# A change to a kernel

A Trainium2 kernel in Tile. Each change is traced through the code before it is run; then its result is given, and at the end why.

## The inputs

From the reference program:

~~~python
kernel_name = 'mk_cond_resid_d2_seqx_r2_135c8f'
~~~

The reference program's inputs, by name, type and shape:

~~~text
x: float32 [64, 128, 2048]
itok_B_0_15: int32 [64]
itok_B_78_3631: int32 [64]
L0_cond_weights: float32 [16, 128, 128]
L1_cond_log_dt: float32 [128]
L1_cond_C: float32 [128, 64, 2]
L1_cond_log_A_real: float32 [128, 64]
L1_cond_A_imag: float32 [128, 64]
L1_cond_D: float32 [128]
~~~

## The kernel

This version passes the check below.

~~~python
import math
from contextlib import ExitStack
import numpy as np
import concourse.bass as bass
import concourse.tile as tile
from concourse import mybir
from concourse._compat import with_exitstack
from concourse.masks import make_identity
F32 = mybir.dt.float32
I32 = mybir.dt.int32
AF = mybir.ActivationFunctionType
ALU = mybir.AluOpType
PSUM = bass.MemoryType.PSUM
DRAM = bass.MemoryType.DRAM
P = 128
MAGIC = 12582912.0
MAGIC12 = 3072.0
TWO_PI = 6.283185
INV_2PI = 1.0 / (2.0 * math.pi)
INV_2PI_HI = round(INV_2PI * 2**14) / 2**14
INV_2PI_LO = INV_2PI - INV_2PI_HI
LN2_HI = round(math.log(2.0) * 2**14) / 2**14
LN2_LO = math.log(2.0) - LN2_HI
LOG2E = 1.0 / math.log(2.0)
DRE, FHI, FLO, PHI = range(4)
AMP, NAMPX, LR, LI = range(4)
NPAR = 4
Q = 128
SEGS = (1024, 1024)
TP = 4
ATAN = [
    c / (4 * math.pi)
    for c in (
        0.9999993329,
        -0.3332985605,
        0.1994653599,
        -0.1390853351,
        0.0964200441,
        -0.0559098861,
        0.0218612288,
        -0.0040540580,
    )
]
def _weave(*chains):
    chains = list(chains)
    while chains:
        for chain in list(chains):
            if chain in chains and next(chain, chain) is chain:
                chains = [c for c in chains if c is not chain]
            yield
def _exp(V, out, x, k, ki):
    V.tensor_scalar(x, x, -87.0, 88.0, ALU.max, ALU.min)
    yield
    V.tensor_scalar(k, x, LOG2E, MAGIC, ALU.mult, ALU.add)
    yield
    V.tensor_scalar(k, k, MAGIC, None, ALU.subtract)
    yield
    V.scalar_tensor_tensor(x, k, -LN2_HI, x, ALU.mult, ALU.add)
    yield
    V.scalar_tensor_tensor(x, k, -LN2_LO, x, ALU.mult, ALU.add)
    yield
    V.tensor_scalar(out, x, 1.0 / math.factorial(8), None, ALU.mult)
    yield
    V.tensor_scalar(ki, k, 127.0, float(2**23), ALU.add, ALU.mult)
    for d in range(7, 0, -1):
        V.scalar_tensor_tensor(out, out, 1.0 / math.factorial(d), x, ALU.add, ALU.mult)
        yield
    V.scalar_tensor_tensor(out, out, 1.0, ki.bitcast(F32), ALU.add, ALU.mult)
    yield
class _Parameters:
    def __init__(self, nc, pool, psp, wk, ident, log_dt, c_in, log_a_real, a_imag):
        self.nc, self.V, self.psp, self.wk, self.ident = nc, nc.vector, psp, wk, ident
        N = self.N = a_imag.shape[1]
        self.pool = pool
        self.logs = self.new("logs", N + 1)
        nc.scalar.dma_start(self.logs[:, 0:1], log_dt.rearrange("(h o) -> h o", o=1))
        nc.scalar.dma_start(self.logs[:, 1 : N + 1], log_a_real)
        self.aim = self.new("aim")
        nc.scalar.dma_start(self.aim, a_imag)
        self.cc = pool.tile([P, N, 2], F32, tag="cc", name="cc")
        nc.scalar.dma_start(self.cc, c_in)
        self.exps = self.new("exps", N + 1)
        self.dre, self.dim = self.new("dre"), self.new("dim")
        self.fhi, self.flo = self.new("fhi"), self.new("flo")
        self.turns = pool.tile([P, 2, 2, N], F32, tag="turns", name="turns")
        self.trig = pool.tile([P, 2, 2, N], F32, tag="trig", name="trig")
        self.half = self.new("half")
        self.em, self.mag, self.den = self.new("em"), self.new("mag"), self.new("den")
        self.ar, self.ai = self.new("ar"), self.new("ai")
        self.gr, self.gi = self.new("gr"), self.new("gi")
        self.phi = pool.tile([P, 2, N], F32, tag="phi", name="phi")
        self.turn1 = pool.tile([P, 2, N], F32, tag="turn1", name="turn1")
    def new(self, name, n=None, dtype=F32):
        return self.pool.tile([P, n or self.N], dtype, tag=name, name=name)
    def rates(self):
        N, V = self.N, self.V
        yield from _exp(V, self.exps, self.logs, self.new("xl_k", N + 1), self.new("xl_ki", N + 1, I32))
        dt = self.exps[:, 0:1]
        V.tensor_scalar(self.dim, self.aim, dt, None, ALU.mult)
        yield
        V.tensor_scalar(self.dre, self.exps[:, 1 : N + 1], dt, -1.0, ALU.mult, ALU.mult)
        yield
    def frequencies(self):
        V, dim, fhi, flo, turns = self.V, self.dim, self.fhi, self.flo, self.turns
        hi, lo = self.new("hi"), self.new("lo")
        tk = self.pool.tile([P, 2, self.N], F32, tag="tk", name="tk")
        V.tensor_scalar(lo, dim, 4097.0, None, ALU.mult)
        yield
        V.tensor_scalar(fhi, dim, INV_2PI, MAGIC12, ALU.mult, ALU.add)
        V.tensor_tensor(hi, lo, dim, ALU.subtract)
        yield
        V.tensor_scalar(fhi, fhi, MAGIC12, None, ALU.subtract)
        V.tensor_tensor(hi, lo, hi, ALU.subtract)
        yield
        V.tensor_scalar(turns[:, 0, 0, :], fhi, 1.0, None, ALU.mult)
        V.tensor_scalar(turns[:, 0, 1, :], fhi, float(Q), None, ALU.mult)
        V.tensor_tensor(lo, dim, hi, ALU.subtract)
        yield
        V.scalar_tensor_tensor(flo, hi, INV_2PI_HI, fhi, ALU.mult, ALU.subtract)
        V.tensor_scalar(tk, turns[:, 0], MAGIC, MAGIC, ALU.add, ALU.subtract)
        yield
        V.scalar_tensor_tensor(flo, lo, INV_2PI_HI, flo, ALU.mult, ALU.add)
        V.tensor_tensor(turns[:, 0], turns[:, 0], tk, ALU.subtract)
        yield
        V.scalar_tensor_tensor(flo, dim, INV_2PI_LO, flo, ALU.mult, ALU.add)
        yield
        for i, steps in enumerate((1.0, float(Q))):
            V.scalar_tensor_tensor(turns[:, 0, i, :], flo, steps, turns[:, 0, i, :], ALU.mult, ALU.add)
        yield
        V.tensor_scalar(tk, turns[:, 0], MAGIC, MAGIC, ALU.add, ALU.subtract)
        yield
        V.tensor_tensor(turns[:, 0], turns[:, 0], tk, ALU.subtract)
        yield
        V.tensor_scalar(turns[:, 1], turns[:, 0], 0.25, None, ALU.add)
        yield
        V.tensor_scalar(tk, turns[:, 1], MAGIC, MAGIC, ALU.add, ALU.subtract)
        yield
        V.tensor_tensor(turns[:, 1], turns[:, 1], tk, ALU.subtract)
        yield
    def sines(self):
        self.nc.scalar.activation(self.trig, self.turns, AF.Sin, scale=TWO_PI)
        self.nc.scalar.activation(self.half, self.turns[:, 0, 0, :], AF.Sin, scale=TWO_PI / 2)
    def decays(self):
        V, x, em = self.V, self.new("x"), self.em
        V.tensor_scalar(x, self.dre, -32.0, 1.0 / 64, ALU.max, ALU.mult)
        yield
        V.tensor_scalar(em, x, 1.0 / math.factorial(9), None, ALU.mult)
        yield
        for d in range(8, 0, -1):
            V.scalar_tensor_tensor(em, em, 1.0 / math.factorial(d), x, ALU.add, ALU.mult)
            yield
        for _ in range(6):
            V.scalar_tensor_tensor(em, em, 2.0, em, ALU.add, ALU.mult)
            yield
    def inverse(self):
        V, are, aim = self.V, self.exps[:, 1 : self.N + 1], self.aim
        big, tmp, ar, ai, den = self.new("big"), self.new("tmp0"), self.ar, self.ai, self.den
        V.scalar_tensor_tensor(big, aim, -1.0, aim, ALU.mult, ALU.max)
        yield
        V.tensor_tensor(big, big, are, ALU.max)
        yield
        V.reciprocal(big, big)
        yield
        V.scalar_tensor_tensor(ar, are, -1.0, big, ALU.mult, ALU.mult)
        V.tensor_tensor(ai, aim, big, ALU.mult)
        yield
        V.tensor_tensor(den, ar, ar, ALU.mult)
        V.tensor_tensor(tmp, ai, ai, ALU.mult)
        yield
        V.tensor_tensor(den, den, tmp, ALU.add)
        yield
        V.reciprocal(den, den)
        yield
        V.tensor_tensor(den, den, big, ALU.mult)
        yield
    def decay_of_chunk(self):
        arg = self.new("arg")
        self.V.tensor_scalar(arg, self.dre, float(Q), None, ALU.mult)
        yield
        yield from _exp(self.V, self.mag, arg, self.new("xm_k"), self.new("xm_ki", None, I32))
    def gains(self):
        V, trig, half, em = self.V, self.trig, self.half, self.em
        zr, zi, nr, ni = self.new("zr"), self.new("zi"), self.new("nr"), self.new("ni")
        t1, t2, gr, gi = self.new("t1"), self.new("t2"), self.gr, self.gi
        V.tensor_tensor(half, half, half, ALU.mult)
        V.tensor_tensor(zr, em, trig[:, 1, 0, :], ALU.mult)
        V.scalar_tensor_tensor(zi, em, 1.0, trig[:, 0, 0, :], ALU.add, ALU.mult)
        V.scalar_tensor_tensor(zr, half, -2.0, zr, ALU.mult, ALU.add)
        cr, ci = self.cc[:, :, 0], self.cc[:, :, 1]
        V.tensor_tensor(t1, ci, zi, ALU.mult)
        V.tensor_tensor(ni, cr, zi, ALU.mult)
        V.tensor_tensor(nr, cr, zr, ALU.mult)
        V.tensor_tensor(t2, ci, zr, ALU.mult)
        V.tensor_tensor(nr, nr, t1, ALU.subtract)
        V.tensor_tensor(ni, ni, t2, ALU.add)
        V.tensor_tensor(gr, nr, self.ar, ALU.mult)
        V.tensor_tensor(t2, nr, self.ai, ALU.mult)
        V.tensor_tensor(t1, ni, self.ai, ALU.mult)
        V.tensor_tensor(gi, ni, self.ar, ALU.mult)
        V.tensor_tensor(gr, gr, t1, ALU.add)
        V.tensor_tensor(gi, gi, t2, ALU.subtract)
        V.tensor_tensor(gr, gr, self.den, ALU.mult)
        V.tensor_tensor(gi, gi, self.den, ALU.mult)
        yield
    def phases(self):
        V, gr, gi, phi = self.V, self.gr, self.gi, self.phi[:, 0, :]
        a, b, z, zz = self.new("a"), self.new("b"), self.new("z"), self.new("zz")
        sw, neg = self.new("sw"), self.new("neg")
        V.scalar_tensor_tensor(a, gr, -1.0, gr, ALU.mult, ALU.max)
        V.scalar_tensor_tensor(b, gi, -1.0, gi, ALU.mult, ALU.max)
        yield
        V.tensor_tensor(z, a, b, ALU.max)
        V.tensor_tensor(sw, b, a, ALU.is_gt)
        yield
        V.tensor_scalar(z, z, 1e-30, None, ALU.max)
        V.tensor_tensor(a, a, b, ALU.min)
        yield
        V.reciprocal(z, z)
        yield
        V.tensor_tensor(z, z, a, ALU.mult)
        yield
        V.tensor_tensor(zz, z, z, ALU.mult)
        V.tensor_scalar(neg, gr, 0.0, None, ALU.is_lt)
        yield
        V.tensor_scalar(phi, zz, ATAN[7], None, ALU.mult)
        yield
        for d in range(6, 0, -1):
            V.scalar_tensor_tensor(phi, phi, ATAN[d], zz, ALU.add, ALU.mult)
            yield
        V.scalar_tensor_tensor(phi, phi, ATAN[0], z, ALU.add, ALU.mult)
        yield
        for mirror, at in ((sw, 0.125), (neg, 0.25)):
            V.tensor_scalar(a, phi, -2.0, at, ALU.mult, ALU.add)
            yield
            V.tensor_tensor(a, a, mirror, ALU.mult)
            yield
            V.tensor_tensor(phi, phi, a, ALU.add)
            yield
        V.tensor_scalar(a, gi, 0.0, -2.0, ALU.is_lt, ALU.mult)
        yield
        V.scalar_tensor_tensor(phi, a, 1.0, phi, ALU.add, ALU.mult)
        yield
        V.tensor_scalar(self.phi[:, 1, :], phi, 0.25, None, ALU.add)
        yield
    def phase_sines(self):
        self.nc.scalar.activation(self.turn1, self.phi, AF.Sin, scale=TWO_PI)
    def sizes(self):
        V, gr, gi = self.V, self.gr, self.gi
        sin, cos = self.turn1[:, 0, :], self.turn1[:, 1, :]
        self.wr, self.wi = self.new("wr"), self.new("wi")
        p, q, self.amp = self.new("p"), self.new("q"), self.new("amp")
        V.tensor_tensor(p, sin, sin, ALU.mult)
        V.tensor_tensor(q, sin, cos, ALU.mult)
        yield
        V.tensor_scalar(p, p, -4.0, 2.0, ALU.mult, ALU.add)
        V.scalar_tensor_tensor(q, q, 4.0, gi, ALU.mult, ALU.mult)
        yield
        V.tensor_tensor(p, p, gr, ALU.mult)
        yield
        V.tensor_tensor(self.amp, p, q, ALU.add)
        yield
        V.tensor_tensor(self.wr, self.amp, cos, ALU.mult)
        V.scalar_tensor_tensor(self.wi, self.amp, -1.0, sin, ALU.mult, ALU.mult)
        yield
    def steps_of_chunk(self):
        self.lr, self.li = self.new("lr"), self.new("li")
        self.V.tensor_tensor(self.lr, self.mag, self.trig[:, 1, 1, :], ALU.mult)
        self.V.tensor_tensor(self.li, self.mag, self.trig[:, 0, 1, :], ALU.mult)
        yield
    def spread(self, name, *rows):
        N, V = self.N, self.V
        out = self.pool.tile([P, 4, 2, N], F32, tag=name, name=name)
        for i, (src, scale) in enumerate(rows):
            V.tensor_scalar(out[:, i], src.unsqueeze(1).to_broadcast([P, 2, N]), scale, None, ALU.mult)
        return out
    def lay(self, name, rows, n, to, swapped=None):
        ps = self.psp.tile([P, 4, P], F32, tag="tr", name=name, bufs=2)
        for k in range(n):
            self.nc.tensor.transpose(ps[:, k, :], rows[:, k].rearrange("p a n -> p (a n)"), self.ident)
        for f in range(2):
            lanes = slice(f * self.N, (f + 1) * self.N)
            got = ps[lanes, 0:n, :].rearrange("p k (j f d) -> p f k j d", f=2, d=2)
            self.V.tensor_copy(to(lanes, f, n), got[:, f])
            if swapped is not None:
                self.V.tensor_copy(to(lanes, f, n)[:, swapped], got[:, 1 - f, swapped])
    def row(self, table, r0):
        return lambda lanes, f, n: table[lanes, r0 : r0 + n, :].rearrange("p k (j d) -> p k j d", d=2)
    def weight(self, lanes, f, n):
        return self.wk[lanes, 0:n, :, f].rearrange("p k (j d) -> p k j d", d=2)
@with_exitstack
def cond_resid_ssm_kernel(
    ctx: ExitStack,
    tc: tile.TileContext,
    x: bass.AP,
    cond: bass.AP,
    length: bass.AP,
    weights: bass.AP,
    log_dt: bass.AP,
    c_in: bass.AP,
    log_a_real: bass.AP,
    a_imag: bass.AP,
    d_in: bass.AP,
    out: bass.AP,
):
    nc = tc.nc
    ctx.enter_context(tc.manual_schedule())
    B, C, L = x.shape
    S = weights.shape[0]
    N = a_imag.shape[1]
    NS = len(SEGS)
    SL = SEGS[0]
    HL = SL // 2
    KK = HL // Q
    NQ = 2 * KK
    BK = 512
    NP = C // 2
    GP = 8 // KK
    NG = NP // GP
    CG = 2 * GP
    NT = NP // TP
    NE = Q + 1
    KP = 2 * Q
    assert sum(SEGS) == L and set(SEGS) == {SL} and KK == 4
    assert C == P == Q and B == P // 2 and N == P // 2 and TP * Q == BK
    I8 = mybir.dt.uint8
    const = ctx.enter_context(tc.tile_pool(name="const", bufs=1))
    tab = ctx.enter_context(tc.tile_pool(name="tab", bufs=1))
    big = ctx.enter_context(tc.tile_pool(name="big", bufs=10))
    s0 = ctx.enter_context(tc.tile_pool(name="s0", bufs=4))
    dram = ctx.enter_context(tc.tile_pool(name="dram", bufs=1, space=DRAM))
    psp = ctx.enter_context(tc.tile_pool(name="psp", bufs=1, space=PSUM))
    scr = [dram.tile([P, C, HL], F32, tag=f"scr{s}", name=f"scr{s}") for s in range(NS)]
    kpad = dram.tile([C, KP], F32, tag="kpad", name="kpad")
    btd = dram.tile([NG, P, GP * 4 * N], F32, tag="btd", name="btd")
    carry = dram.tile([NP, P, 2, B], F32, tag="carry", name="carry")
    ci = const.tile([1, B], I32, tag="ci", name="ci")
    wres = const.tile([P, S, C], F32, tag="wres", name="wres")
    ident = const.tile([P, P], F32, tag="ident", name="ident")
    ptab = const.tile([P, NPAR, NP], F32, tag="ptab", name="ptab")
    mask = const.tile([P, NS, HL], I8, tag="mask", name="mask")
    xbs, w1s = {}, {}
    BT = 2
    QB = SL // BK
    AHEAD = 9
    WAHEAD = 3
    def fetch(s, n):
        xbs[s, n] = big.tile([P, BT, SL], F32, tag="x", name=f"xb_{s}_{n}")
        src = x[n * BT : (n + 1) * BT, :, s * SL : (s + 1) * SL]
        nc.sync.dma_start(xbs[s, n], src.rearrange("b c t -> c b t"))
    def weigh(s, b):
        w1s[s, b] = s0.tile([P, C], F32, tag="w1", name=f"w1_{s}_{b}")
        at = nc.values_load(
            ci[:, b : b + 1],
            engines=(mybir.EngineType.Pool,),
            min_val=0,
            max_val=S - 1,
            skip_runtime_bounds_check_because="it is clamped above",
        )
        nc.gpsimd.tensor_copy(w1s[s, b], wres[:, bass.ds(at, 1), :].rearrange("p s d -> p (s d)"))
    def project(s, b, q, ps, n_banks=1):
        n, r = divmod(b, BT)
        own = xbs[s, n][:, r, :]
        for k in range(n_banks):
            cols = slice((q + k) * BK, (q + k + 1) * BK)
            nc.tensor.matmul(ps[:, k], w1s[s, b], own[:, cols], start=True, stop=True)
        cols = slice(q * BK, (q + n_banks) * BK)
        nc.scalar.copy(own[:, cols], ps.rearrange("p k t -> p (k t)"))
        if q + n_banks == QB:
            to = scr[s].rearrange("(f b) c t -> b c f t", f=2)[b]
            nc.scalar.dma_start(to, own.rearrange("c (f t) -> c f t", f=2))
            del w1s[s, b]
            if r == BT - 1:
                del xbs[s, n]
    def batch0(b):
        if b % BT == 0 and b // BT + AHEAD < B // BT:
            fetch(0, b // BT + AHEAD)
        if b + WAHEAD < B:
            weigh(0, b + WAHEAD)
        project(0, b, 0, psp.tile([P, QB, BK], F32, tag="y", name=f"p0_0_{b}", bufs=2), QB)
    V = nc.vector
    es = [tab.tile([P, TP, 2, NE], F32, tag=f"e{g}", name=f"e_{g}") for g in range(NT)]
    def par_of(row, g, i):
        return gtab[:, row, g * TP + i : g * TP + i + 1]
    def exps(g):
        for i in range(TP):
            nc.scalar.activation(es[g][:, i, 0, :], steps, AF.Exp, scale=par_of(DRE, g, i))
    early = tc.tile_pool(name="early", bufs=1)
    earlies = early.__enter__()
    gtab = earlies.tile([P, NPAR, NP], F32, tag="gtab", name="gtab")
    wk = earlies.tile([P, 2, NP, 2], F32, tag="wk", name="wk")
    drow = earlies.tile([2, NP], F32, tag="drow", name="drow")
    quarter = earlies.tile([P, 1], F32, tag="quarter", name="quarter")
    steps = earlies.tile([P, NE], F32, tag="steps", name="steps")
    with tc.tile_pool(name="setup", bufs=1) as setup:
        craw = setup.tile([1, B], I32, tag="craw", name="craw")
        nc.scalar.dma_start(craw, cond.rearrange("(o b) -> o b", o=1))
        nc.sync.dma_start(wres, weights.rearrange("s c d -> c s d"))
        par = _Parameters(nc, setup, psp, wk, ident, log_dt, c_in, log_a_real, a_imag)
        make_identity(nc, ident)
        for n in range(AHEAD):
            fetch(0, n)
        cf = setup.tile([1, B], F32, tag="cf", name="cf")
        ck = setup.tile([1, B], F32, tag="ck", name="ck")
        V.memset(quarter, math.pi / 2)
        V.memset(wk, 0.0)
        zero = setup.tile([P, Q], F32, tag="zero", name="zero")
        V.memset(zero, 0.0)
        V.tensor_copy(cf, craw)
        V.tensor_scalar(ck, cf, 0.0, float(S), ALU.is_lt, ALU.mult)
        V.tensor_tensor(cf, cf, ck, ALU.add)
        V.tensor_scalar(cf, cf, 0.0, float(S - 1), ALU.max, ALU.min)
        V.tensor_copy(ci, cf)
        V.tensor_tensor(wres, wres, ident.unsqueeze(1).to_broadcast([P, S, C]), ALU.add)
        for b in range(WAHEAD):
            weigh(0, b)
        li = setup.tile([P, 1], I32, tag="li", name="li")
        with nc.allow_non_contiguous_dma(reason="128 gains and 64 lengths"):
            nc.scalar.dma_start(
                drow.rearrange("c (j d) -> c j d", d=2), d_in.rearrange("(j c d) -> c j d", c=2, d=2)
            )
            for f in range(2):
                nc.scalar.dma_start(li[f * B : (f + 1) * B, :], length.rearrange("(b o) -> b o", o=1))
        nc.scalar.dma_start(kpad[:, Q:KP], zero)
        stepi = setup.tile([P, NE], I32, tag="stepi", name="stepi")
        ti = setup.tile([P, HL], I32, tag="ti", name="ti")
        nc.gpsimd.iota(stepi, [[-1, NE]], base=Q, channel_multiplier=0)
        nc.gpsimd.iota(ti, [[1, HL]], base=0, channel_multiplier=0)
        def run(chain, n=None):
            for _ in chain if n is None else zip(range(n), chain):
                pass
        lf = setup.tile([P, 1], F32, tag="lf", name="lf")
        tf = setup.tile([P, HL], F32, tag="tf", name="tf")
        def masks():
            V.tensor_scalar(drow, drow, 1.0, None, ALU.add)
            V.tensor_copy(lf, li)
            V.tensor_copy(steps, stepi)
            yield
            V.tensor_copy(tf, ti)
            yield
            V.tensor_scalar(tf[B:P], tf[B:P], float(HL), None, ALU.add)
            yield
            for s in range(NS):
                if s:
                    V.tensor_scalar(tf, tf, float(SL), None, ALU.add)
                    yield
                V.tensor_scalar(mask[:, s, :], tf, lf, None, ALU.is_lt)
                yield
        run(par.rates())
        freq = par.frequencies()
        others = _weave(par.decays(), par.decay_of_chunk(), par.inverse())
        run(_weave(freq, others), 32)
        run(freq)
        rows = par.spread("rows1", (par.dre, 1.0), (par.fhi, 1.0), (par.flo, 1.0))
        run(others, 12)
        for b in range(3):
            batch0(b)
        par.sines()
        run(others)
        batch0(3)
        par.lay("ppar_1", rows, 3, par.row(gtab, DRE))
        run(par.gains())
        phases = _weave(par.phases(), masks(), par.steps_of_chunk())
        for b in range(4, 10):
            batch0(b)
            run(phases, 12)
            if b >= 6:
                exps(b - 6)
        run(phases)
        rows = par.spread("rows2", (par.phi[:, 0, :], 1.0))
        par.phase_sines()
        par.lay("ppar_2", rows, 1, par.row(gtab, PHI))
        run(par.sizes())
        batch0(10)
        rows = par.spread("rows3", (par.amp, 1.0), (par.amp, -1.0), (par.lr, 1.0), (par.li, 1.0))
        batch0(11)
        par.lay("ppar_3", rows, 4, par.row(ptab, AMP), swapped=1)
        rows = par.spread("rows4", (par.wr, 1.0), (par.wi, 1.0))
        par.lay("ppar_4", rows, 2, par.weight)
    ts, ks = {}, {}
    tmp = tc.tile_pool(name="tmp", bufs=1)
    tmps = tmp.__enter__()
    def angles(g):
        t = ts[g] = tmps.tile([P, 2, TP, NE], F32, tag="t", name=f"t_{g}", bufs=4)
        a, r = t[:, 0], t[:, 1]
        for i in range(TP):
            V.tensor_scalar(a[:, i, :], steps, par_of(FHI, g, i), None, ALU.mult)
            yield
        V.tensor_scalar(r, a, MAGIC, MAGIC, ALU.add, ALU.subtract)
        yield
        V.tensor_tensor(a, a, r, ALU.subtract)
        yield
        for i in range(TP):
            V.tensor_scalar(r[:, i, :], steps, par_of(FLO, g, i), par_of(PHI, g, i), ALU.mult, ALU.add)
            yield
        V.tensor_tensor(a, a, r, ALU.add)
        yield
        V.tensor_scalar(r, a, MAGIC, MAGIC, ALU.add, ALU.subtract)
        yield
        V.tensor_tensor(a, a, r, ALU.subtract)
        yield
        V.scalar_tensor_tensor(r, a, -1.0, a, ALU.mult, ALU.max)
        later(2, sines, g)
        if g % 4 == 3 and g + 1 < NT:
            for k in range(4):
                later(2 + (k + 1) // 2, exps, g + 1 + k)
        yield
    def sines(g):
        nc.scalar.activation(ts[g][:, 0], ts[g][:, 0], AF.Sin, scale=TWO_PI)
        nc.scalar.activation(ts[g][:, 1], ts[g][:, 1], AF.Sin, bias=quarter, scale=-TWO_PI)
    def products(g):
        V.tensor_tensor(es[g][:, :, 1, :], ts[g][:, 0], es[g][:, :, 0, :], ALU.mult)
        yield
        V.tensor_tensor(es[g][:, :, 0, :], ts[g][:, 1], es[g][:, :, 0, :], ALU.mult)
        del ts[g]
        for lag, step in ((3, lags), (4, keep_lags), (6, gain_lags), (8, store_lags)):
            later(lag, step, g)
        yield
    def lags(g):
        pk = ks[g] = psp.tile([2, TP, Q], F32, tag="tr", name=f"pk_{g}", bufs=2)
        for i in range(TP):
            for part in range(2):
                w = wk[:, part, g * TP + i, :]
                nc.tensor.matmul(pk[:, i, :], w, es[g][:, i, part, 1:NE], start=(part == 0), stop=(part == 1))
    def keep_lags(g):
        krow = tmps.tile([2, TP, Q], F32, tag="krow", name=f"krow_{g}", bufs=3)
        nc.scalar.copy(krow, ks[g])
        ks[g] = krow
    def gain_lags(g):
        last = ks[g][:, :, Q - 1]
        V.tensor_tensor(last, last, drow[:, g * TP : (g + 1) * TP], ALU.add)
    def store_lags(g):
        h0 = 2 * g * TP
        nc.gpsimd.dma_start(kpad[h0 : h0 + 2 * TP, 0:Q].rearrange("(p c) q -> c p q", c=2), ks.pop(g))
    SPAN = 28
    pieces = [(s, b, q) for s in range(1, NS) for b in range(B) for q in range(QB)]
    FILL = 12
    begun = told = done = 0
    def due(i):
        return min(len(pieces), FILL + (len(pieces) - FILL) * (i + 1) // SPAN)
    def some(n):
        nonlocal done
        for s, b, q in pieces[done : done + n]:
            weights_for(done + WAHEAD * QB + 1)
            project(s, b, q, psp.tile([P, 1, BK], F32, tag="tr", name=f"p0_{s}_{b}_{q}", bufs=2))
            done += 1
    def fetches(n):
        nonlocal begun
        while begun < min(n + BT * QB, len(pieces)):
            fetch(pieces[begun][0], pieces[begun][1] // BT)
            begun += BT * QB
    def weights_for(n):
        nonlocal told
        while told < min(n, len(pieces)):
            weigh(*pieces[told][:2])
            told += QB
    plan = {}
    def later(lag, step, g):
        plan.setdefault(now + lag, []).append((step, g))
    def tables():
        for g in range(NT + 2):
            if g < NT:
                yield from angles(g)
            elif g > NT:
                yield from [None] * 12
            if g >= 2:
                yield from products(g - 2)
    making = tables()
    for now in range(12, B + 9):
        if now < B:
            batch0(now)
        for step, g in plan.pop(now, ()):
            step(g)
        for _ in range(6):
            next(making, None)
        if now == 60:
            fetches(FILL)
    assert not plan and next(making, None) is None
    tmp.__exit__(None, None, None)
    early.__exit__(None, None, None)
    s1 = ctx.enter_context(tc.tile_pool(name="s1", bufs=2))
    xs, us, ss, bts, tts, ys = {}, {}, {}, {}, {}, {}
    half = [slice(0, B), slice(B, P)]
    NI = NS * NG
    def seg(i):
        return divmod(i, NG)
    def load(i):
        s, g = seg(i)
        xs[i] = big.tile([P, CG, HL], F32, tag="x", name=f"x_{i}")
        nc.sync.dma_start(xs[i], scr[s][:, g * CG : (g + 1) * CG, :])
    def toeplitz(i):
        s, g = seg(i)
        tts[i] = s1.tile([P, CG, Q], F32, tag="tt", name=f"tt_{i}")
        row = kpad[g * CG : (g + 1) * CG, :]
        nc.gpsimd.dma_start(tts[i], bass.AP(row.tensor, row.offset, [[1, P], [KP, CG], [1, Q]]))
    def input_weights(i):
        s, g = seg(i)
        bts[i] = s1.tile([P, GP, 4, N], F32, tag="bt", name=f"bt_{i}")
        if s > 0:
            nc.sync.dma_start(bts[i].rearrange("p d k m -> p (d k m)"), btd[g])
            return
        pb = psp.tile([P, GP, 4, N], F32, tag="tr", name=f"pb_{i}", bufs=2)
        for d in range(GP):
            pair = g * GP + d
            for part in range(2):
                to = pb[:, d, part : 4 - part : 3 - 2 * part, :]
                nc.tensor.transpose(to, es[pair // TP][:, pair % TP, part, 1:NE], ident)
        nc.scalar.copy(bts[i], pb)
    def keep_weights(i):
        s, g = seg(i)
        if s == 0 and NS > 1:
            nc.sync.dma_start(btd[g], bts[i].rearrange("p d k m -> p (d k m)"))
    def channel(n):
        return n % 2 * 2 + n // 2
    def turn(i, n):
        c = channel(n)
        u = s1.tile([P, KK, P], F32, tag="u", name=f"u_{i}_{n}", bufs=CG + 2)
        tr = psp.tile([P, KK, P], F32, tag="tr", name=f"tr_{i}_{n}", bufs=2)
        for k in range(KK):
            nc.tensor.transpose(tr[:, k, :], xs[i][:, c, k * Q : (k + 1) * Q], ident)
        nc.scalar.copy(u, tr)
        us[i, n] = u
    def states(i):
        s, g = seg(i)
        ss[i] = s1.tile([P, GP, 3, KK + 1, 2, B], F32, tag="s", name=f"s_{i}", bufs=2)
        first = ss[i][:, :, :, 0, 0, :]
        if s == 0:
            nc.gpsimd.memset(first, 0.0)
        else:
            for d in range(GP):
                nc.gpsimd.dma_start(first[:, d, 0:2], carry[g * GP + d])
    def inputs(i, n):
        s, g = seg(i)
        d, c = divmod(n, 2)
        nv = BK - B if s == NS - 1 else BK
        v = psp.tile([P, BK], F32, tag="v", name=f"v_{i}_{n}", bufs=2)
        w = bts[i][:, d, 2 * c : 2 * c + 2, :].rearrange("p k m -> p (k m)")
        nc.tensor.matmul(v[:, 0:nv], w, us[i, n].rearrange("p k r -> p (k r)")[:, 0:nv], start=True, stop=True)
        for part, row in ((0, AMP), (1, NAMPX)):
            lanes = half[c ^ part]
            own = ss[i][half[c], d, part, 1:, :, :].rearrange("p k f b -> p (k f b)")
            amp = ptab[lanes, row, g * GP + d : g * GP + d + 1]
            nc.scalar.activation(own[:, 0:nv], v[lanes, 0:nv], AF.Copy, scale=amp)
    def scan(i, lo, hi):
        s, g = seg(i)
        st = ss[i]
        def times(row, new, src, own, d):
            pair = g * GP + d
            factor = ptab[:, row, pair : pair + 1]
            nc.vector.scalar_tensor_tensor(new[:, d, 0:2], src, factor, own[:, d, 0:2], ALU.mult, ALU.add)
        for m in range(max(lo, 1 if s == 0 else 0), min(hi, NQ if s < NS - 1 else NQ - 1)):
            f, k = divmod(m, KK)
            old, own = st[:, :, :, k, f, :], st[:, :, :, k + 1, f, :]
            new = st[:, :, :, 0, 1, :] if m == KK - 1 else own
            for d in range(GP):
                times(LR, new, old[:, d, 0:2], own, d)
                if d == 0:
                    nc.vector.tensor_scalar(old[:, :, 2], old[:, :, 0], -1.0, None, ALU.mult)
            for d in range(GP):
                times(LI, new, old[:, d, 1:3], new, d)
    def carry_on(i):
        s, g = seg(i)
        if s < NS - 1:
            for d in range(GP):
                nc.gpsimd.dma_start(carry[g * GP + d], ss[i][:, d, 0:2, KK, 1, :])
    def inside(i, n):
        if n % 2 == 0:
            ys[i, n // 2] = psp.tile([P, 2, KK, Q], F32, tag="y", name=f"y_{i}_{n}", bufs=2)
        y = ys[i, n // 2][:, n % 2]
        u = us.pop((i, n))
        for k in range(KK):
            nc.tensor.matmul(
                y[:, k, :], u[:, k, :], tts[i][:, n, :], start=(k == 0), stop=False, skip_group_check=True
            )
    def outputs(i, d):
        s, g = seg(i)
        pair = g * GP + d
        st = ss[i]
        e = es[pair // TP]
        for k in range(KK):
            for part in range(2):
                for c in range(2):
                    nc.tensor.matmul(
                        ys[i, d][:, c, k, :],
                        st[half[c], d, part, k, :, :].rearrange("p f b -> p (f b)"),
                        e[half[c], pair % TP, part, 0:Q],
                        start=False,
                        stop=(part == 1),
                        skip_group_check=True,
                    )
        keep_k = mask[:, s, :].rearrange("r (k t) -> r k t", k=KK)
        nc.vector.copy_predicated(
            xs[i][:, d::2, :].rearrange("r c (k t) -> r c k t", k=KK),
            keep_k.unsqueeze(1).to_broadcast([P, 2, KK, Q]),
            ys.pop((i, d))[:, :, :, ::-1],
        )
    def store(i):
        s, g = seg(i)
        for f in range(2):
            t0 = s * SL + f * HL
            nc.sync.dma_start(out[:, g * CG : (g + 1) * CG, t0 : t0 + HL], xs[i][half[f]])
        del xs[i]
    def iteration(i):
        nxt = i + 1 < NI
        if i + 2 < NI and seg(i + 2)[0] > 0:
            input_weights(i + 2)
        if i + 3 < NI:
            load(i + 3)
        fetches(due(i + 1))
        if nxt:
            toeplitz(i + 1)
            if seg(i + 1)[0] == 0:
                input_weights(i + 1)
            states(i + 1)
        quota = due(i) - done
        for n in range(CG):
            if nxt:
                turn(i + 1, n)
            if nxt and n > 0:
                inputs(i + 1, n - 1)
            if i >= 0:
                inside(i, n)
            some(quota * (n + 1) // CG - quota * n // CG)
        if i > 0:
            store(i - 1)
        if i >= 0:
            carry_on(i)
        if nxt:
            inputs(i + 1, CG - 1)
            keep_weights(i + 1)
            scan(i + 1, 0, 2 if seg(i + 1)[0] == 0 else 1)
        for d in range(GP):
            if i >= 0:
                outputs(i, d)
            if nxt and d == 0:
                scan(i + 1, 2, 3) if seg(i + 1)[0] == 0 else scan(i + 1, 1, 2)
        if nxt:
            scan(i + 1, 3 if seg(i + 1)[0] == 0 else 2, NQ)
    load(0)
    load(1)
    some(8)
    for i in range(-1, NI):
        iteration(i)
    store(NI - 1)
_INS = [
    "x",
    "itok_B_0_15",
    "itok_B_78_3631",
    "L0_cond_weights",
    "L1_cond_log_dt",
    "L1_cond_C",
    "L1_cond_log_A_real",
    "L1_cond_A_imag",
    "L1_cond_D",
]
def kernel(**inputs):
    import concourse.bacc as bacc
    from concourse.bass_utils import run_bass_kernel_spmd
    nc = bacc.Bacc("TRN2", target_bir_lowering=False, num_devices=1)
    arrays, args = {}, []
    for name in _INS:
        a = np.ascontiguousarray(inputs[name])
        arrays[f"in_{name}_dram"] = a
        args.append(nc.dram_tensor(f"in_{name}_dram", a.shape, mybir.dt.from_np(a.dtype), kind="ExternalInput").ap())
    shape = arrays["in_x_dram"].shape
    args.append(nc.dram_tensor("out_0_dram", shape, F32, kind="ExternalOutput").ap())
    with tile.TileContext(nc) as tc:
        cond_resid_ssm_kernel(tc, *args)
    r = run_bass_kernel_spmd(nc, [arrays], core_ids=[0])
    return r.results[0]["out_0_dram"]
~~~

## The check

Each version is built for the chip and then run in the instruction-level simulator with its race detector on. The run must end, and the outputs must be finite and agree with the reference within bounds. A version can fail by a data race, a semaphore race, a deadlock, NaN or inf, wrong values, a read of memory that it has not written, or a refusal by the build. The simulator fills memory that was never written with NaN and refuses most reads of bytes that still belong to an earlier tile. Tile gives a tile its slot at its first write; tiles of one tag take their slots in the order in which the code first writes them, while other ready work may be reordered; a deadlock over slots is found when the kernel is built.

## Change 1, to the kernel above

~~~diff
--- before.py
+++ after.py
@@ -320,6 +320,8 @@
     NT = NP // TP
     NE = Q + 1
     KP = 2 * Q
+    NR = 32
+    NL = 25
     assert sum(SEGS) == L and set(SEGS) == {SL} and KK == 4
     assert C == P == Q and B == P // 2 and N == P // 2 and TP * Q == BK
     I8 = mybir.dt.uint8
@@ -331,6 +333,7 @@
     psp = ctx.enter_context(tc.tile_pool(name="psp", bufs=1, space=PSUM))
     scr = [dram.tile([P, C, HL], F32, tag=f"scr{s}", name=f"scr{s}") for s in range(NS)]
     kpad = dram.tile([C, KP], F32, tag="kpad", name="kpad")
+    dbyrow = dram.tile([C], F32, tag="dbyrow", name="dbyrow")
     btd = dram.tile([NG, P, GP * 4 * N], F32, tag="btd", name="btd")
     carry = dram.tile([NP, P, 2, B], F32, tag="carry", name="carry")
     ci = const.tile([1, B], I32, tag="ci", name="ci")
@@ -388,7 +391,9 @@
     earlies = early.__enter__()
     gtab = earlies.tile([P, NPAR, NP], F32, tag="gtab", name="gtab")
     wk = earlies.tile([P, 2, NP, 2], F32, tag="wk", name="wk")
-    drow = earlies.tile([2, NP], F32, tag="drow", name="drow")
+    dcol = earlies.tile([P, NT // 4], F32, tag="dcol", name="dcol")
+    some_l = earlies.tile([P, NL], F32, tag="some_l", name="some_l")
+    pick = earlies.tile([P, TP, Q], F32, tag="pick", name="pick")
     quarter = earlies.tile([P, 1], F32, tag="quarter", name="quarter")
     steps = earlies.tile([P, NE], F32, tag="steps", name="steps")
     with tc.tile_pool(name="setup", bufs=1) as setup:
@@ -415,9 +420,11 @@
             weigh(0, b)
         li = setup.tile([P, 1], I32, tag="li", name="li")
         with nc.allow_non_contiguous_dma(reason="128 gains and 64 lengths"):
-            nc.scalar.dma_start(
-                drow.rearrange("c (j d) -> c j d", d=2), d_in.rearrange("(j c d) -> c j d", c=2, d=2)
+            nc.gpsimd.dma_start(
+                dbyrow.rearrange("(j d c) -> j d c", d=2, c=2), d_in.rearrange("(j c d) -> j d c", c=2, d=2)
             )
+            for i in range(TP):
+                nc.gpsimd.dma_start(dcol[i * NR : (i + 1) * NR, :], dbyrow.rearrange("(h r) -> r h", r=NR))
             for f in range(2):
                 nc.scalar.dma_start(li[f * B : (f + 1) * B, :], length.rearrange("(b o) -> b o", o=1))
         nc.scalar.dma_start(kpad[:, Q:KP], zero)
@@ -425,13 +432,34 @@
         ti = setup.tile([P, HL], I32, tag="ti", name="ti")
         nc.gpsimd.iota(stepi, [[-1, NE]], base=Q, channel_multiplier=0)
         nc.gpsimd.iota(ti, [[1, HL]], base=0, channel_multiplier=0)
+        lint = setup.tile([P, NL], I32, tag="lint", name="lint")
+        rows16 = setup.tile([P, TP, 8, 16], I32, tag="rows16", name="rows16")
+        rows1 = setup.tile([P, TP, 8, 16], I32, tag="rows1", name="rows1")
+        lane = setup.tile([P, 1], I32, tag="lane", name="lane")
+        lanef = setup.tile([P, 1], F32, tag="lanef", name="lanef")
+        nc.gpsimd.iota(lint[:, 0:8], [[16, 8]], base=0, channel_multiplier=0)
+        nc.gpsimd.iota(lint[:, 8:24], [[1, 16]], base=0, channel_multiplier=0)
+        nc.gpsimd.iota(lint[:, 24:25], [[0, 1]], base=Q, channel_multiplier=0)
+        nc.gpsimd.iota(lane, [[0, 1]], base=0, channel_multiplier=1)
+        nc.gpsimd.iota(rows16, [[NR, TP], [-1, 8], [0, 16]], base=7, channel_multiplier=0)
+        nc.gpsimd.iota(rows1, [[NR, TP], [0, 8], [-1, 16]], base=8 + 15, channel_multiplier=0)
         def run(chain, n=None):
             for _ in chain if n is None else zip(range(n), chain):
                 pass
         lf = setup.tile([P, 1], F32, tag="lf", name="lf")
         tf = setup.tile([P, HL], F32, tag="tf", name="tf")
         def masks():
-            V.tensor_scalar(drow, drow, 1.0, None, ALU.add)
+            V.tensor_scalar(dcol, dcol, 1.0, None, ALU.add)
+            V.tensor_copy(some_l, lint)
+            V.tensor_copy(lanef, lane)
+            yield
+            picked = pick.rearrange("p i q -> p (i q)")
+            V.tensor_scalar(picked, rows16.rearrange("p i a b -> p (i a b)"), lanef, None, ALU.is_equal)
+            yield
+            V.scalar_tensor_tensor(
+                picked, rows1.rearrange("p i a b -> p (i a b)"), lanef, picked, ALU.is_equal, ALU.add
+            )
+            yield
             V.tensor_copy(lf, li)
             V.tensor_copy(steps, stepi)
             yield
@@ -479,58 +507,77 @@
     ts, ks = {}, {}
     tmp = tc.tile_pool(name="tmp", bufs=1)
     tmps = tmp.__enter__()
+    parts = tmps.tile([P, NP, NR], F32, tag="parts", name="parts")
+    whole = tmps.tile([P, NP, NL], F32, tag="whole", name="whole")
+    last = tmps.tile([P, NP, 1], F32, tag="last", name="last")
+    def partial_angles(k):
+        own = parts[:, :, 0:NL]
+        by_l = some_l.unsqueeze(1).to_broadcast([P, NP, NL])
+        def of(row, n):
+            return gtab[:, row, :].unsqueeze(2).to_broadcast([P, NP, n])
+        if k == 0:
+            nc.gpsimd.memset(parts, 0.0)
+            V.tensor_tensor(own, of(FHI, NL), by_l, ALU.mult)
+            V.tensor_scalar(whole, own, MAGIC, MAGIC, ALU.add, ALU.subtract)
+        elif k == 1:
+            V.tensor_tensor(own, own, whole, ALU.subtract)
+            V.tensor_tensor(whole, of(FLO, NL), by_l, ALU.mult)
+        else:
+            V.tensor_tensor(own, own, whole, ALU.add)
+            V.tensor_tensor(parts[:, :, 0:8], parts[:, :, 0:8], of(PHI, 8), ALU.add)
+            V.tensor_tensor(parts[:, :, 24:25], parts[:, :, 24:25], of(PHI, 1), ALU.add)
+            V.tensor_scalar(last, parts[:, :, 24:25], MAGIC, MAGIC, ALU.add, ALU.subtract)
+            V.tensor_tensor(last, parts[:, :, 24:25], last, ALU.subtract)
+    def turn_parts(g):
+        ps[g] = psp.tile([P, P], F32, tag="tr", name=f"pa_{g}", bufs=2)
+        nc.tensor.transpose(ps[g], parts[:, g * TP : (g + 1) * TP, :].rearrange("p i r -> p (i r)"), ident)
+    def keep_parts(g):
+        a = tmps.tile([P, P], F32, tag="a", name=f"a_{g}", bufs=2)
+        nc.scalar.copy(a, ps[g])
+        ps[g] = a
+    def add_parts(g):
+        a = ps[g]
+        ps[g] = psp.tile([P, TP, Q], F32, tag="v", name=f"pt_{g}", bufs=2)
+        nc.tensor.matmul(
+            ps[g].rearrange("p i q -> p (i q)"), a, pick.rearrange("p i q -> p (i q)"), start=True, stop=True
+        )
     def angles(g):
-        t = ts[g] = tmps.tile([P, 2, TP, NE], F32, tag="t", name=f"t_{g}", bufs=4)
+        t = ts[g] = tmps.tile([P, 2, TP, NE], F32, tag="t", name=f"t_{g}", bufs=3)
         a, r = t[:, 0], t[:, 1]
-        for i in range(TP):
-            V.tensor_scalar(a[:, i, :], steps, par_of(FHI, g, i), None, ALU.mult)
-            yield
-        V.tensor_scalar(r, a, MAGIC, MAGIC, ALU.add, ALU.subtract)
-        yield
-        V.tensor_tensor(a, a, r, ALU.subtract)
-        yield
-        for i in range(TP):
-            V.tensor_scalar(r[:, i, :], steps, par_of(FLO, g, i), par_of(PHI, g, i), ALU.mult, ALU.add)
-            yield
-        V.tensor_tensor(a, a, r, ALU.add)
-        yield
-        V.tensor_scalar(r, a, MAGIC, MAGIC, ALU.add, ALU.subtract)
-        yield
-        V.tensor_tensor(a, a, r, ALU.subtract)
-        yield
-        V.scalar_tensor_tensor(r, a, -1.0, a, ALU.mult, ALU.max)
-        later(2, sines, g)
-        if g % 4 == 3 and g + 1 < NT:
-            for k in range(4):
-                later(2 + (k + 1) // 2, exps, g + 1 + k)
-        yield
+        V.tensor_scalar(r[:, :, 1:NE], ps[g], MAGIC, MAGIC, ALU.add, ALU.subtract)
+        V.tensor_tensor(a[:, :, 1:NE], ps.pop(g), r[:, :, 1:NE], ALU.subtract)
+        V.tensor_copy(a[:, :, 0:1], last[:, g * TP : (g + 1) * TP, :])
+        V.tensor_scalar(r.bitcast(I32), a.bitcast(I32), 0x7FFFFFFF, None, ALU.bitwise_and)
     def sines(g):
         nc.scalar.activation(ts[g][:, 0], ts[g][:, 0], AF.Sin, scale=TWO_PI)
         nc.scalar.activation(ts[g][:, 1], ts[g][:, 1], AF.Sin, bias=quarter, scale=-TWO_PI)
     def products(g):
         V.tensor_tensor(es[g][:, :, 1, :], ts[g][:, 0], es[g][:, :, 0, :], ALU.mult)
-        yield
         V.tensor_tensor(es[g][:, :, 0, :], ts[g][:, 1], es[g][:, :, 0, :], ALU.mult)
         del ts[g]
-        for lag, step in ((3, lags), (4, keep_lags), (6, gain_lags), (8, store_lags)):
-            later(lag, step, g)
-        yield
     def lags(g):
-        pk = ks[g] = psp.tile([2, TP, Q], F32, tag="tr", name=f"pk_{g}", bufs=2)
-        for i in range(TP):
-            for part in range(2):
-                w = wk[:, part, g * TP + i, :]
-                nc.tensor.matmul(pk[:, i, :], w, es[g][:, i, part, 1:NE], start=(part == 0), stop=(part == 1))
+        pk = ks[g] = psp.tile([P, Q], F32, tag="tr", name=f"pk_{g}", bufs=2)
+        pairs = slice(g // 4 * 16, g // 4 * 16 + 16)
+        for part in range(2):
+            for i in range(TP):
+                w = wk[:, part, pairs, :].rearrange("p k c -> p (k c)")
+                nc.tensor.matmul(
+                    pk[i * NR : (i + 1) * NR, :], w, es[g][:, i, part, 1:NE], start=(part == 0), stop=(part == 1)
+                )
     def keep_lags(g):
-        krow = tmps.tile([2, TP, Q], F32, tag="krow", name=f"krow_{g}", bufs=3)
+        krow = tmps.tile([P, Q], F32, tag="krow", name=f"krow_{g}", bufs=3)
         nc.scalar.copy(krow, ks[g])
         ks[g] = krow
     def gain_lags(g):
-        last = ks[g][:, :, Q - 1]
-        V.tensor_tensor(last, last, drow[:, g * TP : (g + 1) * TP], ALU.add)
+        at = ks[g][:, Q - 1 : Q]
+        V.tensor_tensor(at, at, dcol[:, g // 4 : g // 4 + 1], ALU.add)
     def store_lags(g):
         h0 = 2 * g * TP
-        nc.gpsimd.dma_start(kpad[h0 : h0 + 2 * TP, 0:Q].rearrange("(p c) q -> c p q", c=2), ks.pop(g))
+        to = kpad[h0 : h0 + 2 * TP, 0:Q].rearrange("(i c) q -> c i q", c=2)
+        krow = ks.pop(g)
+        for c in range(2):
+            r0 = g % 4 * 8 + c
+            nc.gpsimd.dma_start(to[c], krow[r0 : r0 + 3 * 34 + 1 : 34, :])
     SPAN = 28
     pieces = [(s, b, q) for s in range(1, NS) for b in range(B) for q in range(QB)]
     FILL = 12
@@ -553,28 +600,34 @@
         while told < min(n, len(pieces)):
             weigh(*pieces[told][:2])
             told += QB
-    plan = {}
-    def later(lag, step, g):
-        plan.setdefault(now + lag, []).append((step, g))
-    def tables():
-        for g in range(NT + 2):
-            if g < NT:
-                yield from angles(g)
-            elif g > NT:
-                yield from [None] * 12
-            if g >= 2:
-                yield from products(g - 2)
-    making = tables()
-    for now in range(12, B + 9):
-        if now < B:
-            batch0(now)
-        for step, g in plan.pop(now, ()):
-            step(g)
-        for _ in range(6):
-            next(making, None)
+    ps = {}
+    FIRST = 15
+    STEPS = {
+        12: store_lags,
+        10: gain_lags,
+        8: keep_lags,
+        7: lags,
+        6: products,
+        4: sines,
+        3: angles,
+        2: add_parts,
+        1: keep_parts,
+        0: turn_parts,
+    }
+    for now in range(12, B):
+        batch0(now)
+        if now < FIRST:
+            partial_angles(now - 12)
+        if now < 18:
+            exps(2 * now - 20)
+            exps(2 * now - 19)
+        for lag, step in STEPS.items():
+            g, odd = divmod(now - FIRST - lag, 2)
+            if not odd and 0 <= g < NT:
+                step(g)
         if now == 60:
             fetches(FILL)
-    assert not plan and next(making, None) is None
+    assert not ps and not ts and not ks
     tmp.__exit__(None, None, None)
     early.__exit__(None, None, None)
     s1 = ctx.enter_context(tc.tile_pool(name="s1", bufs=2))
@@ -693,12 +746,12 @@
             keep_k.unsqueeze(1).to_broadcast([P, 2, KK, Q]),
             ys.pop((i, d))[:, :, :, ::-1],
         )
-    def store(i):
-        s, g = seg(i)
-        for f in range(2):
+    def store(i, d=None):
+        s, g = seg(i)
+        own = slice(0, CG) if d is None else slice(d, CG, 2)
+        for f, queue in ((0, nc.sync), (1, nc.sync if d is None else nc.scalar)):
             t0 = s * SL + f * HL
-            nc.sync.dma_start(out[:, g * CG : (g + 1) * CG, t0 : t0 + HL], xs[i][half[f]])
-        del xs[i]
+            queue.dma_start(out[:, g * CG : (g + 1) * CG, t0 : t0 + HL][:, own], xs[i][half[f], own])
     def iteration(i):
         nxt = i + 1 < NI
         if i + 2 < NI and seg(i + 2)[0] > 0:
@@ -731,6 +784,8 @@
         for d in range(GP):
             if i >= 0:
                 outputs(i, d)
+            if not nxt:
+                store(i, d)
             if nxt and d == 0:
                 scan(i + 1, 2, 3) if seg(i + 1)[0] == 0 else scan(i + 1, 1, 2)
         if nxt:
@@ -740,7 +795,6 @@
     some(8)
     for i in range(-1, NI):
         iteration(i)
-    store(NI - 1)
 _INS = [
     "x",
     "itok_B_0_15",
~~~

### Trace

1. The hunks, in the diff's order.
   - Constants `NR = 32`, `NL = 25`.
   - DRAM tile `dbyrow [C]`.
   - In `early`, `drow` goes; `dcol`, `some_l` and `pick` come.
   - `d_in` goes through `dbyrow` to `dcol` on the gpsimd queue.
   - In `setup`, new tiles `lint`, `rows16`, `rows1`, `lane`, `lanef` and six iotas.
   - `masks()` gains two steps before `V.tensor_copy(lf, li)`.
   - In `tmps`, `parts`, `whole`, `last`, `a`; `t` falls to 3 buffers; `lags` writes `pk [P, Q]`; `store_lags` issues two strided DMAs.
   - A fixed `STEPS` schedule replaces `plan` and `making`.
   - `store` takes `d`, and the last iteration stores each half of its channels separately.

2. Values of `pick`. Row block i, entry a: `rows16` gives 32i + 7 − a, whose multiplier in `lint` is 16(7 − a). `rows1` gives 32i + 23 − b, with multiplier 15 − b. The sum is 127 − (16a + b). `steps` columns 1..128 hold 127..0, so q = 0 gives 127 and q = 127 gives 0. Column 0 needs 128, which is entry 24, kept in `last`. PHI is added to entries 0..7 and 24 only, so each angle receives it once. Entries 25..31 are zeroed by the memset of `parts`. The numbers agree.

3. Values of `lags`. For g, `pairs` starts at 16·(g//4) and w has 32 columns. Pair 4g + i is column 2(4(g%4) + i) + c, at row 32i of `pk`, so row 8(g%4) + c + 34i. `r0` and step 34 match; the largest is 25 + 102 = 127. `dcol[32i + r, h] = dbyrow[32h + r]`, and `dbyrow[2·pair + c]` is the gain of that pair and c. These agree too.

4. Do interleaved accumulations in one `pk` bank clear each other? Each i writes its own 32-partition quadrant, and the Trainium skill's PSUM page gives the zero region as bank × written quadrants, with groups in different quadrants independent. Part 0 starts in quadrants 0..3, part 1 adds in each. Independent.

5. PSUM space: `y` 2 × 2 banks, `tr` 2, `v` 2, total 8, unchanged; `pt_` is 4·128·4 = 2048 bytes, one bank. `angles` reads `ps[g]` once per VectorE instruction beside an SBUF operand, which is legal.

6. Schedule. `turn_parts(0)` at now = 15 follows `partial_angles(2)` at 14. g = 15 stores at 15 + 12 + 30 = 57, before B = 64. `exps` covers 4..15 at now = 12..17, and 0..3 at b = 6..9. `r.bitcast` overwrites column 0 of r, which had not been written, before `sines` reads it. Nothing missing.

7. New names in `setup`: who else uses those tags? `_Parameters` is built with `pool = setup`, and `spread(self, name, ...)` does `self.pool.tile([P, 4, 2, N], F32, tag=name, name=name)`. The call is `rows = par.spread("rows1", (par.dre, 1.0), ...)`. The new line is `rows1 = setup.tile([P, TP, 8, 16], I32, tag="rows1", name="rows1")`. One pool, `bufs=1`, one tag: both tiles are 2048 bytes and share one slot.

8. Order of accesses to that slot. The iota on gpsimd writes the I32 tile first and takes the slot. The next tile's first write is the VectorE `V.tensor_scalar(out[:, i], ...)` inside `spread`, issued after `run(freq)`, before `batch0(0)`. It must have the I32 tile released. The I32 tile's last reader is in `masks()`: `picked, rows1.rearrange("p i a b -> p (i a b)"), lanef, picked, ALU.is_equal, ALU.add`. `masks()` first advances in `run(phases, 12)` at b = 4, later on the same VectorE stream. So the spread write waits for a release that follows a VectorE instruction written behind it.

9. Can that reader be brought forward? It needs only `rows1`, `lanef` and `picked`, so a free reordering could issue it early. The kernel, however, enters `tc.manual_schedule()`, which by its name keeps VectorE in the written order; its definition is not printed. With that order the wait is a cycle: the spread write cannot pass, and everything behind it on VectorE, the reader included, stays put.

10. The other shared tag, `li`. `setup` holds `li = setup.tile([P, 1], I32, tag="li", ...)` and `steps_of_chunk` does `self.new("li")`, also in `setup`. Before the change, the first trip of `_weave(par.phases(), masks(), par.steps_of_chunk())` ran `V.tensor_copy(lf, li)` in masks' first step, just ahead of the write of `self.li` in the third chain's first step. Now masks' first step ends after `V.tensor_copy(lanef, lane)`, its second after the first `pick` write, its third after the second; `tensor_copy(lf, li)` is in the fourth. `self.li` is written in round one, so its slot is still held by the lengths tile with a reader three rounds behind. A second cycle of the same kind, which the old ordering had avoided.

11. Remaining places. `setup` grows by 100 + 2048 + 2048 + two small columns; the deciding total depends on S. The tail `store(i, d)` sends channels d, d+2 after `outputs(i, d)` wrote exactly `xs[i][:, d::2]`, and `store(i-1)` in the same iteration handles the previous one. Dropping `del xs[i]` only leaves Python references. The step-34 partition slice is in dim 0 of the DMA, where the skill's DMA page takes the partition.

12. Weighing. The arithmetic, banks and schedule hold. The tag `rows1` puts two tiles with overlapping lifetimes into one buffer, with the earlier tile's reader behind the later tile's first write on VectorE; `li` repeats it. The first is met at the first `spread`. A slot cycle is expected to be found when the kernel is built. The remaining chance is that the order may be changed to issue the readers early.

Verdict before the run: it deadlocks (chance of passing: 6 in 100).

### Result

The version deadlocked.

~~~text
DeadlockException: Deadlock detected!
Tile rows1_284 (needed by I-285, InstTensorScalarPtr from kernel.py::274) is waiting for a slot of tag 'rows1' (without tag= or offset=, a tile's tag is its name) of pool 'setup' (bufs=1); all of that tag's slots are held by rows1_205.
Tile w1_0_8_424 (needed by I-428, InstTensorCopy from kernel.py::362) is waiting for a slot of tag 'w1' of pool 's0' (bufs=4); all of that tag's slots are held by w1_0_4_312, w1_0_5_324, w1_0_6_346, w1_0_7_388.
Tile xb_0_12_446 (needed by I-447, InstDMACopy from kernel.py::352) is waiting for a slot of tag 'x' of pool 'big' (bufs=10); all of that tag's slots are held by xb_0_10_322, xb_0_11_386, xb_0_2_149, xb_0_3_151, xb_0_4_153, xb_0_5_155, xb_0_6_157, xb_0_7_159, xb_0_8_161, xb_0_9_300.
If the tiles on a line above must be live at the same time, raise bufs= for their tag or give some of them another tag.
  line 820, in kernel: with tile.TileContext(nc) as tc:
~~~

## Trying a fix

Steps 7 and 8 found it: `rows1_284`, needed by I-285 in `spread`, waits in pool `setup` (bufs=1) for the slot that the integer tile `rows1_205` holds. The `w1` and `x` waits follow. Step 10's `li` cycle stands behind it, so both tiles need tags of their own.

~~~diff
--- before.py
+++ after.py
@@ -419,5 +419,5 @@
         for b in range(WAHEAD):
             weigh(0, b)
-        li = setup.tile([P, 1], I32, tag="li", name="li")
+        li = setup.tile([P, 1], I32, tag="lens", name="lens")
         with nc.allow_non_contiguous_dma(reason="128 gains and 64 lengths"):
             nc.gpsimd.dma_start(
@@ -435,5 +435,5 @@
         lint = setup.tile([P, NL], I32, tag="lint", name="lint")
         rows16 = setup.tile([P, TP, 8, 16], I32, tag="rows16", name="rows16")
-        rows1 = setup.tile([P, TP, 8, 16], I32, tag="rows1", name="rows1")
+        rows1 = setup.tile([P, TP, 8, 16], I32, tag="rowsb", name="rowsb")
         lane = setup.tile([P, 1], I32, tag="lane", name="lane")
         lanef = setup.tile([P, 1], F32, tag="lanef", name="lanef")
~~~

With tags `rowsb` and `lens`, neither `spread` nor `steps_of_chunk` waits for a reader written behind it, and no other new tag in `setup` matches one of `_Parameters`. The pool grows by 2048 bytes plus one small padded column; room for that depends on S. The integer-to-float compares, the bitwise mask and the four quadrant groups in `pk` now run for the first time. They look sound, so a pass is likely. Chance of passing: 82 in 100.

The patched version was refused by the build.

~~~text
ValueError: Unable to balance aps with more than 3 dims for APs dbyrow_77 and in_L1_cond_D_dram with shapes [128, 1, 1, 1] and [32, 2, 2, 1]; aps [[1, 128], [1, 1], [1, 1], [1, 1]] and [[4, 32], [1, 2], [2, 2], [1, 1]]
  Generated at kernel.py:423
  line 820, in kernel: with tile.TileContext(nc) as tc:
~~~

### A second try, on top of the first

The first fault is gone: the message names no slot, and a build refusal that it hid now shows. At kernel.py:423 the gain copy writes `dbyrow` in the order j, d, c from `in_L1_cond_D_dram`. The destination is one run, [1, 128]. The source order is j, c, d, so its steps are 4 over 32, 1 over 2 and 2 over 2. The last step is not 1, which adds the [1, 1] entry: four dims, where the message allows three. The change's new `d_in.rearrange("(j c d) -> j d c", c=2, d=2)` set it off. A repair must keep the permutation and drop a dim. One DMA per c leaves source [4, 32], [1, 2] and destination [4, 32], [2, 2], each at most three with its unit entry.

~~~diff
--- before.py
+++ after.py
@@ -421,7 +421,9 @@
         li = setup.tile([P, 1], I32, tag="lens", name="lens")
         with nc.allow_non_contiguous_dma(reason="128 gains and 64 lengths"):
-            nc.gpsimd.dma_start(
-                dbyrow.rearrange("(j d c) -> j d c", d=2, c=2), d_in.rearrange("(j c d) -> j d c", c=2, d=2)
-            )
+            for c in range(2):
+                nc.gpsimd.dma_start(
+                    dbyrow.rearrange("(j d c) -> j d c", d=2, c=2)[:, :, c],
+                    d_in.rearrange("(j c d) -> j d c", c=2, d=2)[:, :, c],
+                )
             for i in range(TP):
                 nc.gpsimd.dma_start(dcol[i * NR : (i + 1) * NR, :], dbyrow.rearrange("(h r) -> r h", r=NR))
~~~

Each copy now needs three dims, balanced as 32, 2, 1, and the two together write all 128 words of `dbyrow` once. The four reads into `dcol` also need three: 32, 2, 1. The strided copies in `store_lags` and the split `store` stay at three or fewer. What remains is a later refusal, or a run-time fault in the bitwise mask or the quadrant groups of `pk`, none of which has been simulated yet. A pass is likely. Chance of passing: 82 in 100.

The patched version passed the check.

The pass confirms both steps: separate slots end the cycle, and one copy per c meets the three-dim bound; nothing ran on a chip. The patch cures both faults for the check, adds no ordering and keeps the whole change, for 2048 bytes and a small column more in `setup`. The `lens` rename was not run alone, so the `li` cycle is not proven. The first forecast missed the refusal. The second try misstates one count: `dcol` has `NT // 4` = 4 columns, so its four reads balance as 32, 4, 1, which is still three dims.

## Why change 1 failed

Two faults stood in the change.

The first is over slots. At `bufs=1` a tag has one slot, and the next tile's first write waits for the earlier tile's last use. The check's rules state that a tile gets its slot at its first write, and the deadlock message bears out the wait. Before the change no other tile in `setup` had the tag of the first `spread`, and `V.tensor_copy(lf, li)` ran ahead of the write of `self.li`.

The second showed once the first was gone. After balancing, the two sides of a DMA may have at most three dims, and a strided last dim (step 2 here) costs a unit dim; the first half comes from the build's refusal, the second is read from its printed patterns. The old `drow` copy took `d_in` as c, j, d, whose last dim is contiguous, so three dims were enough. The new copy put c last, with step 2 in the source. Taking one c at a time removes that dim and keeps the permutation.

On a chip. The build stops while the instructions are being ordered, so no program exists and nothing reaches a chip.

The trace in hindsight. The deadlock forecast was right. Steps 7 and 8 decided it.

Step 1 is false in "`masks()` gains two steps before `V.tensor_copy(lf, li)`": the hunk adds three `yield` lines ahead of that copy, so it gains three, as step 10 counts. Step 11 is false in "`setup` grows by 100 + 2048 + 2048 + two small columns": by step 7 the new `rows1` shares the slot that the spread's tile of that tag already had, so the failing version adds 2048 only once, for `rows16`.

Step 9 rested on a guess about `tc.manual_schedule()`, whose definition is not printed; the message settles the doubt that the reader might be issued early. Step 10's second cycle was reported in no run; the patched version lacks it, since the lengths tile has the tag `lens`. Step 11 left the `setup` total open; the patched version, which does add 2048 twice, still builds.

The trace never counted the dims of the copy from `d_in` to `dbyrow`. Step 3 checked only its values, and step 11's remaining places left it out, so the refusal stayed unseen behind the deadlock.

To carry over. When a change adds tiles to a pool that a helper also fills with `tag=name`, compare each new tag with every name the helper passes; on a match at `bufs=1`, check that the earlier tile's last reader stands before the later tile's first write. For a new DMA that permutes dims, count the dims of both sides after balancing, with one more on each where either side's last dim is strided.
